# A change to a kernel

A Trainium2 kernel in raw Bass. Each change is traced through the code before it is run; then its result is given, and at the end why.

## The inputs

From the reference program:

~~~python
kernel_name = 'mk_conv_attn_hybrid_d2_conv_nchw128_r4_6133c3'
~~~

The reference program's inputs, by name, type and shape:

~~~text
x: float32 [16, 32, 56, 56]
L0_conv_w2: float32 [32, 32, 1, 3]
L0_conv_p6w: float32 [1, 32, 7, 1]
L0_conv_w7: float32 [32, 1, 1, 5]
L0_conv_w8: float32 [32, 1, 5, 5]
L0_conv_p9w: float32 [1, 1, 7, 32]
L1_attn_Wq: float32 [32, 32]
L1_attn_bq: float32 [32]
L1_attn_Wk: float32 [32, 32]
L1_attn_bk: float32 [32]
L1_attn_Wv: float32 [32, 32]
L1_attn_bv: float32 [32]
L1_ffn_router_w: float32 [32, 8]
L1_ffn_router_b: float32 [8]
L1_ffn_expert_w: float32 [8, 32, 32]
L1_ffn_expert_b: float32 [8, 32]
~~~

## The kernel

This version passes the check below. Parts that the changes do not touch are left out, as marked.

~~~python
import math
from contextlib import ExitStack
from typing import NamedTuple
import numpy as np
import concourse.bass as bass
from concourse import mybir
F32 = mybir.dt.float32
F16 = mybir.dt.float16
ALU = mybir.AluOpType
ACT = mybir.ActivationFunctionType
AX = mybir.AxisListType
N, C, H, W = 16, 32, 56, 56
P = 128
G = P // C
NG = N // G
T = H * W
TILE = 448
NT = T // TILE
# ... lines 19 to 24 left out
XW, XTOP, XLEFT = W + 6, 4, 6
XLEN = (H + 2 * XTOP) * XW + 12
XS_LEN = XLEN - 2 * (G - 1)
YW, YTOP, YLEFT = W + 4, 3, 2
YLEN = (H + 2 * YTOP) * YW + 8
YS_LEN = (H + YTOP) * YW + 4
GR = 2 * XW
ORDER_0, ORDER = 15, 55
ORDER_F = 29
class Ahead(NamedTuple):
# ... lines 35 to 44 left out
    w_in: object
    w_zero: object
# ... lines 47 to 57 left out
def newton_rsqrt(link, eng, r, v, t):
    link(eng.tensor_tensor(t, r, r, ALU.mult))
    link(eng.tensor_tensor(t, t, v, ALU.mult))
    link(eng.tensor_scalar(t, t, -0.5, 1.5, ALU.mult, ALU.add))
    return link(eng.tensor_tensor(r, r, t, ALU.mult))
# ... lines 63 to 81 left out
def finish_tensors(nc, ctx):
    def sb(name, shape, dt=F32):
        return ctx.enter_context(nc.sbuf_tensor("fi_" + name, shape, dt))
    def sem(name):
        return ctx.enter_context(nc.semaphore("fi_" + name))
    return Ahead(sb("ident", [P, P]), sb("ident16", [P, P], F16), sb("rev", [P, E]), sb("wv", [P, C + 1]),
                 sb("wv0", [P, C + 1]), sb("wz", [P, WZ]), sb("wz0", [P, WZ]), sb("wz16", [P, WZ], F16),
                 sb("SUMS", [P, 2, NC * P]), sb("RES", [P, 2, NC, C]), sem("w_in"), sem("w_zero"), sem("w_step"),
                 sem("w_ready"), [sem(f"sums_in{b}") for b in range(2)], [sem(f"res_in{b}") for b in range(2)])
def prepare(nc, x, wts, scr):
    with ExitStack() as ctx:
# ... lines 93 to 96 left out
        def sem(name):
            return ctx.enter_context(nc.semaphore(name))
# ... lines 99 to 116 left out
        Xp = sb("Xp", [P, XLEN])
        T2 = sb("T2", [P, YLEN])
        TT = sb("TT", [P, 2, 4 * G, P])
        stacks = sb("stacks", [P, G * XS_LEN])
        XS = stacks[:].rearrange("p (n l) -> p n l", n=G)
        stacks2 = sb("stacks2", [P, G * YS_LEN])
        T2S = stacks2[:].rearrange("p (n l) -> p n l", n=G)
        XI = T2[:, 0:T]
# ... lines 125 to 128 left out
        TK, XH = sb("TK", [P, NC, C]), sb("XH", [P, NC, C])
        YU, KS = sb("YU", [P, NC * P], F16), sb("KS", [P, T], F16)
        first = token_places(TK[:], XH[:], YU[:], KS[:])
        own = [first]
# ... lines 133 to 137 left out
                                    v[:, NC * C:NC * C + NC * P // 2].bitcast(F16),
                                    v[:, NC * C + NC * P // 2:size].bitcast(F16)))
        stats = sb("stats", [P, NT, 6])
        mv = sb("mv", [P, 2])
        var, rs, tmp1 = sb("var", [P, 1]), sb("rs", [P, 1]), sb("tmp1", [P, 1])
        gsb, gT = sb("gsb", [P, G * P]), sb("gT", [P, G * P])
        adder = sb("adder", [P, P])
        lhs10 = sb("lhs10", [P, 2, G, C])
        lsum, lvar, lrs, ltmp = (sb(n, [P, NC]) for n in ("lsum", "lvar", "lrs", "ltmp"))
        psA = ps("psA", [P, 2, 512])
# ... lines 148 to 161 stand in the diff
        def image(name, r):
            return scr[name][bass.ds(r, 1)].rearrange("a p f -> (a p) f")
# ... lines 164 to 176 stand in the diff
        def yrows(ap, row, col, rows=TR):
            a = row * YW + col
            return ap[..., a:a + rows * YW].rearrange("p (r w) -> p r w", w=YW)[:, :, 0:W]
        @block.sync
        def _(sp):
            def load(g):
                sp.dma_start(XI, x_g[bass.ds(g, 1)].rearrange("a p t -> (a p) t")).then_inc(x_in, 16)
            load(0)
            for dst, name in ((ident, "ident"), (ident16, "ident16"), (eye4, "eye4"), (w8s, "w8s"), (w8e, "w8e"),
                              (w7e, "w7e")):
                sp.dma_start(dst[:], wts[name]).then_inc(w_in, 16)
            sp.dma_start(p6[:], wts["p6"]).then_inc(w_in, 16)
            sp.dma_start(p9[:].rearrange("p a c -> p (a c)"), wts["p9"]).then_inc(w_in, 16)
            sp.wait_ge(w_zero, 1)
            sp.dma_start(lhs2[0:C, 0, :], wts["w2t"][0]).then_inc(w_in, 16)
            sp.dma_start(lhs2[C:2 * C, 0, :], wts["w2t"][2]).then_inc(w_in, 16)
            sp.dma_start(lhs2[0:C, 1, :], wts["w2t"][1]).then_inc(w_in, 16)
            sp.dma_start(wqk[1:C, :, :], wts["wqk"][1:C, :].rearrange("p (a c) -> p a c", a=2)).then_inc(w_in, 16)
            sp.dma_start(wqk[0:1, :, :], wts["bqk"].rearrange("p (a c) -> p a c", a=2)).then_inc(w_in, 16)
            sp.dma_start(wqk0[1:C, :, :], wts["wqk"][0:1, :].broadcast_to([C - 1, 2 * C]).rearrange(
# ... lines 197 to 203 stand in the diff
                sp.wait_ge(val_ready, r + 1)
                sp.dma_start(image("val", r), z.XH.rearrange("p k c -> p (k c)")).then_inc(val_out, 16)
                if n + 1 < G and not alone:
                    if n == 0:
# ... lines 208 to 256 stand in the diff
                    for n in range(G):
                        last = nc.tensor.matmul(psA[C * n:C * n + C, i % 2, 0:TILE], lhs2[:, j, :],
                                                xrows(XS[:, n], XTOP + TR * i, XLEFT - 1 + j),
                                                start=(j == 0), stop=(j == 1))
# ... lines 261 to 289 stand in the diff
                            w, v = lhs8[:, j, :], xrows(XS[:, n], TR * i + 2 * j, 2)
                        else:
                            w, v = lhs10[:, j - 5, n, :], yrows(T2S[:, n], TR * i + YTOP * (6 - j), YLEFT)
                        last = nc.tensor.matmul(o, w, v, start=(j == 0), stop=(j == 6))
                    if j == 6:
                        last.then_inc(conv5_full, 1)
                    if j < len(beside):
                        part, *args = beside[j]
                        part(*args)
            def turn_output(g):
                pe.wait_ge(x1_ready, g * NT + NT)
                for k in range(NT):
                    u = G * NT + k
                    pe.wait_ge(t_free, g * TSETS + u - 1)
                    for q in range(min(G, NC - G * k)):
                        a = (G * k + q) * P
                        last = nc.tensor.transpose(psT[:, u % 2, q * P:(q + 1) * P], X1[:, a:a + P], ident[:])
                    last.then_inc(t_full, 1)
            def turn_keys(m, n, s, z=first):
                if s == 0:
                    pe.wait_ge(y16_ready, m * G + n + 1)
                if s == 0 and z is not first:
# ... lines 312 to 319 left out
            def queries(m, n, i, z=first):
# ... lines 321 to 324 left out
                nc.tensor.matmul(psQ[:, (KSETS + i) % 3, 0:TILE], mstack[:], z.KS[:, i * TILE:(i + 1) * TILE],
                                 start=True, stop=True).then_inc(q_full, 1)
            def step(g, new, old, more):
                m = g - 1
                def keys_of(n):
                    return [(turn_keys, m, n, s) for s in range(KSETS)] if old else []
                def queries_of(n):
                    return [(queries, m, n, i) for i in range(NT)] if old else []
                def run(parts):
                    for part, *args in parts:
                        part(*args)
                if not new:
                    for n in range(G):
                        for s in range(KSETS):
                            turn_keys(m, n, s, own[n])
# ... lines 340 to 368 stand in the diff
                    turn_output(g)
# ... lines 370 to 376 stand in the diff
                act.wait_ge(conv3_full, g * NT + i + 1)
                nc.scalar.activation(yrows(T2[:], YTOP + TR * i, YLEFT),
# ... lines 379 to 397 stand in the diff
                if n >= 1 and z is first:
                    act.wait_ge(us_out, m * G * 16 + n * 16)
                act.wait_ge(xh_ready, m * G + n + 1)
                for s in (0, 2):
                    nc.scalar.activation(z.Y16[:, :, s, :], z.XH, ACT.Copy).then_inc(y_high, 1)
            def keys(m, n, z=first):
                for s in range(KSETS):
                    a = 8 * s * P
                    w = min(8 * P, T - a)
                    act.wait_ge(k_full, (m * G + n) * KSETS + s + 1)
                    nc.scalar.activation(z.KS[:, a:a + w], psQ[:, s % 3].bitcast(F16)[:, 0:w], ACT.Copy).then_inc(ks_ready, 1)
            def query_high(m, n, tiles=range(NT), z=first):
                for i in tiles:
                    act.wait_ge(q_full, (m * G + n) * NT + i + 1)
                    nc.scalar.activation(z.US[:, i * TILE:(i + 1) * TILE], psQ[:, (KSETS + i) % 3, 0:TILE],
                                         ACT.Copy).then_inc(u_hi, 1)
            def step(g, new, old, more):
                m = g - 1
                if old and not new:
# ... lines 417 to 422 stand in the diff
                            high_parts(m, n, own[n])
                        if n >= 1:
                            query_high(m, n - 1, z=own[n - 1])
                    return
                if old:
# ... lines 428 to 477 stand in the diff
                if new:
                    act.wait_ge(conv5_full, g * NT + NT)
                    tm4 = TM.rearrange("p (n k c) -> p n k c", n=G, k=NC)
                    for k in range(NT):
                        u = G * NT + k
                        q = min(G, NC - G * k)
                        act.wait_ge(t_full, g * TSETS + u + 1)
                        v = psT[:, u % 2, 0:q * P].rearrange("p (q n c) -> p n q c", n=G, c=C)
                        nc.scalar.activation(TK[:, G * k:G * k + q, :], v[:, 0], ACT.Copy)
                        nc.scalar.activation(tm4[:, 1:G, G * k:G * k + q, :], v[:, 1:G], ACT.Copy).then_inc(t_free, 1)
                if old:
                    act.wait_ge(ks_out, m * G * 16 + G * 16)
# ... lines 490 to 496 stand in the diff
                if old:
                    for n in range(G):
# ... lines 499 to 505 stand in the diff
            base = [0]
            def mark(ins):
                done[0] += 1
                return ins.then_inc(order, 1)
            def settled():
                dve.wait_ge(order, base[0] + done[0])
            def link(ins):
                mark(ins)
                settled()
            nc.vector.memset(lhs2[:], 0.0)
            nc.vector.memset(wqk[:], 0.0)
            nc.vector.memset(wqk0[:], 0.0).then_inc(w_zero, 1)
            nc.vector.memset(Xp[:], 0.0)
            nc.vector.memset(X1[:, T:NC * P], 0.0)
            nc.vector.memset(lhs10[:], 0.0).then_inc(w_zero, 1)
            dve.wait_ge(w_zero, 2)
            dve.wait_ge(w_in, 16 * NW)
# ... lines 523 to 535 left out
            last.then_inc(w_dve, 1)
            dve.wait_ge(w_pe, 1)
            link(nc.vector.tensor_scalar(mfull[:], psG[:, 0:P], 1.0 / math.sqrt(C), None, ALU.mult))
# ... lines 539 to 543 left out
            nc.vector.memset(tmp1[:], 0.0).then_inc(w_dve, 1)
            x3 = X1[:, 0:T].rearrange("p (r w) -> p r w", w=W)
            xi3 = XI.rearrange("p (r w) -> p r w", w=W)
            def statistics(g):
                dve.wait_ge(x_in, g * 16 + 16)
# ... lines 549 to 553 left out
                nc.vector.tensor_scalar(var[:], mv[:, 1:2], GN_EPS, None, ALU.add).then_inc(stat_var, 1)
            def normalise(g):
                dve.wait_ge(stat_std, g + 1)
                link(nc.vector.reciprocal(rs[:], rs[:]))
                newton_rsqrt(link, nc.vector, rs[:], var[:], tmp1[:])
                nc.vector.tensor_scalar(xrows(Xp[:], XTOP, XLEFT, H), xi3, mv[:, 0:1], rs[:],
                                        ALU.subtract, ALU.mult).then_inc(xp_ready, 1)
            def taps5(rows):
                for i in rows:
                    link(nc.vector.scalar_tensor_tensor(out=x3, in0=xrows(Xp[:], 2 * i, 10, H), scalar=w8e[:, i:i + 1],
                                                        in1=x3, op0=ALU.mult, op1=ALU.add))
            def per_token(a):
                return a[:].unsqueeze(2).broadcast_to([P, NC, C])
            def token_norm(m, n, fill, z=first):
                r = m * G + n
                if n == 0 or z is not first:
                    dve.wait_ge(t_free, m * TSETS + TSETS)
                else:
                    dve.wait_ge(tk_in, m * (G - 1) * 16 + n * 16)
                link(nc.vector.tensor_reduce(lsum[:], z.TK, AX.X, ALU.add))
                link(nc.vector.tensor_scalar(lsum[:], lsum[:], 1.0 / C, None, ALU.mult))
                if n >= 1 and z is first:
                    dve.wait_ge(val_out, m * G * 16 + n * 16)
                nc.vector.tensor_tensor(z.XH, z.TK, per_token(lsum), ALU.subtract).then_inc(tm_cen, 1)
                if fill:
                    taps5(fill)
                dve.wait_ge(tm_sq, r + 1)
                link(nc.vector.tensor_reduce(lvar[:], z.SQ, AX.X, ALU.add))
                nc.vector.tensor_scalar(lvar[:], lvar[:], 1.0 / C, LN_EPS, ALU.mult, ALU.add).then_inc(tm_var, 1)
                dve.wait_ge(tm_std, r + 1)
                link(nc.vector.reciprocal(lrs[:], lrs[:]))
                newton_rsqrt(link, nc.vector, lrs[:], lvar[:], ltmp[:])
                nc.vector.tensor_tensor(z.XH, z.XH, per_token(lrs), ALU.mult).then_inc(xh_ready, 1)
                dve.wait_ge(xh_ready, r + 1)
                dve.wait_ge(y_high, r * 2 + 1)
                link(nc.vector.tensor_tensor(z.Y16[:, :, 1, :], z.XH, z.Y16[:, :, 0, :], ALU.subtract))
                link(nc.vector.tensor_copy(z.Y16[:, :, 3, :], z.Y16[:, :, 1, :]))
                dve.wait_ge(y_high, r * 2 + 2)
                nc.vector.memset(z.Y16[:, :, :, 0:1], 1.0).then_inc(y16_ready, 1)
                dve.wait_ge(res_ready, r + 1)
                nc.vector.memset(z.XH[:, :, 0:1], 1.0).then_inc(val_ready, 1)
            def query_low(m, n, z=first):
# ... lines 596 to 599 left out
            def taps_row(rows):
                for i in rows:
                    last = nc.vector.scalar_tensor_tensor(out=x3, in0=yrows(T2[:], YTOP, i, H), scalar=w7e[:, i:i + 1],
# ... lines 603 to 607 left out
            def mixing(g):
                dve.wait_ge(gram_done, g * 2 * G + 2 * G)
                nc.vector.tensor_copy(gsb[:], psG[:]).then_inc(gram_out, 1)
# ... lines 611 to 613 left out
                for s in range(G):
                    for i, t in ((0, s), (1, G - 1 - s)):
                        if i == 0 or s < G - 1:
                            v = psT[C * s:C * s + C, 1 - i].rearrange("p (n s c) -> p s n c", n=G, s=G)[:, t]
                            last = nc.vector.tensor_tensor(lhs10[C * s:C * s + C, i], v, p69[C * s:C * s + C, i].unsqueeze(
                                1).broadcast_to([C, G, C]), ALU.mult)
                last.then_inc(lhs10_ready, 1)
            def step(g, new, old, more):
                m = g - 1
                if old:
                    base[0] = FIRST + (g - 1) * ORDER if new else base[0] + done[0]
                done[0] = 0
                def add(tiles):
                    for i in tiles:
                        dve.wait_ge(conv5_full, g * NT + i + 1)
                        v = X1[:, i * TILE:(i + 1) * TILE]
                        nc.vector.tensor_tensor(v, psA[:, (NT + i) % 2, 0:TILE], v, ALU.add).then_inc(x1_ready, 1)
                if old and not new:
                    for n in range(G + 1):
                        if n < G:
                            token_norm(m, n, (), own[n])
# ... lines 635 to 642 stand in the diff
                        dve.wait_ge(t_full, g * TSETS)
                    nc.vector.scalar_tensor_tensor(out=x3, in0=xrows(Xp[:], 0, 10, H), scalar=w8e[:, 0:1], in1=xi3,
                                                   op0=ALU.mult, op1=ALU.add).then_inc(xi_used, 1)
                    dve.wait_ge(xi_used, g + 1)
                    inside, end = YTOP * YW + YLEFT, (YTOP + H - 1) * YW + YLEFT + W
                    nc.vector.memset(T2[:, 0:inside], 0.0)
                    nc.vector.memset(T2[:, inside + W:inside + W + (H - 1) * YW].rearrange(
# ... lines 650 to 658 stand in the diff
                    dve.wait_ge(t2_ready, g * NT + NT)
                    taps_row((0, 1))
                if old:
                    query_low(m, 1)
                    token_norm(m, 2, ())
                if new:
                    mixing(g)
                    taps_row((2, 3, 4))
                    dve.wait_ge(taps_done, g + 1)
# ... lines 668 to 670 left out
                if new:
                    add((1,))
                if old:
                    token_norm(m, 3, ())
                if new:
                    add((2,))
                    if more:
                        statistics(g + 1)
                    add((3,))
                    if more:
                        normalise(g + 1)
                    add((4,))
                if old:
                    query_low(m, 3)
                if new:
                    add((5, 6))
                if old:
                    dve.wait_ge(val_out, m * G * 16 + G * 16)
                if more:
                    assert done[0] == (ORDER if old else ORDER_0), done[0]
            statistics(0)
# ... lines 692 to 698 stand in the diff
            return ctx.enter_context(nc.sbuf_tensor("at_" + name, shape, dt))
        def ps(name, shape, dt=F32):
            return ctx.enter_context(nc.psum_tensor("at_" + name, shape, dt))
        def sem(name):
            return ctx.enter_context(nc.semaphore("at_" + name))
        B = 3
        HALF = P // 2
        NF = NC - 1
        TF = NF * P
        QUADS = NF // G
        STEPS = NT * QUADS + 1
        SU = 2 * STEPS
        XPAIRS = 2 * STEPS
        AHEAD = 6
        PRS = 6
        LOADS = 6
        KS, US, UH = sb("KS", [P, B, T], F16), sb("US", [P, B, T], F16), sb("UH", [P, B, T], F16)
# ... lines 716 to 728 left out
        k_in = [sem(f"k_in{b}") for b in range(B)]
        names = "c_in s_full p_ready p_used v_full x_full x_done negm_ready mrow_ready m_in o_ready order"
        (c_in, s_full, p_ready, p_used, v_full, x_full, x_done, negm_ready, mrow_ready, m_in, o_ready,
         order) = map(sem, names.split())
        o_out = [sem(f"o_out{b}") for b in range(B)]
# ... lines 734 to 736 left out
        def place(m, pair):
# ... lines 738 to 742 left out
        def pairs_of(n, s):
            m, first = (n + 1, 2 * (s + AHEAD)) if s + AHEAD < STEPS else (n + 2, 2 * (s + AHEAD - STEPS))
            return [(m, first), (m, first + 1)] if m < N else []
# ... lines 746 to 748 left out
        def _(sp):
# ... lines 750 to 764 left out
            def store(n):
                sp.wait_ge(o_ready, n * NT + NT)
                sp.dma_start(scr["sums"][n], O[:, n % B]).then_inc(o_out[n % B], 16)
            def finish_weights():
                sp.wait_ge(fin.w_zero, 1)
                sp.dma_start(fin.ident[:], wts["ident"]).then_inc(fin.w_in, 16)
                sp.dma_start(fin.ident16[:], wts["ident16"]).then_inc(fin.w_in, 16)
                sp.dma_start(fin.rev[:], wts["rev"]).then_inc(fin.w_in, 16)
                for dst, dst0, w, b, n in ((fin.wv, fin.wv0, "Wv", "bv", C), (fin.wz, fin.wz0, "wz", "bz", WZ)):
                    for s in range(G):
                        sp.dma_start(dst[C * s + 1:C * s + C, 0:n], wts[w][1:C, :]).then_inc(fin.w_in, 16)
                        sp.dma_start(dst[C * s:C * s + 1, 0:n], wts[b]).then_inc(fin.w_in, 16)
                        sp.dma_start(dst0[C * s + 1:C * s + C, 0:n], wts[w][0:1, :].broadcast_to([C - 1, n])).then_inc(
                            fin.w_in, 16)
# ... lines 779 to 787 left out
            for n in range(N):
# ... lines 789 to 793 left out
                store(n)
# ... lines 795 to 800 left out
        def _(pe):
# ... lines 802 to 818 left out
            def maxima(m, pair):
                b, at = m % B, place(m, pair)
# ... lines 821 to 918 left out
        def _(pool):
            for t in (fin.wv, fin.wv0, fin.wz, fin.wz0):
                nc.gpsimd.memset(t[:], 0.0)
            nc.gpsimd.memset(fin.SUMS[:, :, T:NC * P], 1.0).then_inc(fin.w_zero, 1)
            pool.wait_ge(fin.w_zero, 1)
            pool.wait_ge(fin.w_in, 16 * FI_LOADS)
# ... lines 925 to 935 left out
        def _(dve):
            def maxima(m, pair):
                at = place(m, pair)
# ... lines 939 to 946 left out
            def max_parts(m):
                dve.wait_ge(x_done, place(m, XPAIRS - 1) + 2)
# ... lines 949 to 963 left out
            def step(n, s):
                pairs = pairs_of(n, s)
                if turns(n, s):
                    max_parts(n + 1)
                    dve.wait_ge(negm_ready, 2 * n + 4)
                if pairs:
                    maxima(*pairs[0])
                if turns(n, s):
                    max_halves(n + 1)
                if pairs:
                    maxima(*pairs[1])
            for pair in range(XPAIRS):
                maxima(0, pair)
            for s in range(STEPS - AHEAD, STEPS):
                step(-1, s)
            for n in range(N):
                for s in range(STEPS):
                    step(n, s)
def finish(nc, scr, out, fin):
    with ExitStack() as ctx:
# ... lines 984 to 987 left out
        def sem(name):
            return ctx.enter_context(nc.semaphore("fi_" + name))
# ... lines 990 to 1001 left out
        XH, SQ = sb("XH", [P, NC, C]), sb("SQ", [P, NC, C])
# ... lines 1003 to 1014 left out
        (o_full, o_done, t1_ready, t1_cen, t1_sq, t1_var, t1_std, xh_ready, z_high, z16_ready, k_full, zs_ready,
         l_full, lg_ready, gap_ready, gap_exp, gates_ready, e_full, we_ready, half_folded, folded, set_done, out_ready,
         order) = map(sem, names.split())
        out_done = [sem(f"out_done{b}") for b in range(2)]
# ... lines 1019 to 1023 left out
        def steps(eng, step):
            for n in range(FIRST):
                step(n, n % TURN, n // 2)
            with eng.Fori(0, (N - TURN) // TURN) as i:
                for n in range(FIRST, FIRST + TURN):
                    step(i * TURN + n, n % TURN, i * 2 + n // 2)
            for n in range(N - 1, N + 1):
                step(n, n % TURN, n // 2)
# ... lines 1032 to 1034 left out
        def _(sp):
# ... lines 1036 to 1044 left out
            def store(n, b):
                o = out[bass.ds(n, 1)].rearrange("a c h w -> (a c) (h w)")
                full = QSETS - 1
                sp.wait_ge(out_ready, n + 1)
                for q in range(G):
                    sp.dma_start(o[:, 0:full * G * P].rearrange("c (k q p) -> c k q p", q=G, p=P)[:, :, q],
                                 OUT[C * q:C * q + C, b, 0:full * P].rearrange("c (k p) -> c k p", p=P)).then_inc(
                                     out_done[b], 16)
                sp.dma_start(o[:, full * G * P:T], OUT[0:C, b, full * P:full * P + LAST]).then_inc(out_done[b], 16)
            def step(n, c, r):
                b = c % 2
                if beyond(n, 0) and (not isinstance(n, int) or n + 1 < N):
                    load(n + 1, 1 - b)
                if beyond(n, 1):
                    store(n - 2, b)
            steps(sp, step)
            store(N - 1, 1)
# ... lines 1062 to 1064 left out
        def _(pe):
# ... lines 1066 to 1113 left out
            def step(n, c, r):
                b = c % 2
                m, mb, mc = n - 1, 1 - b, (c - 1) % TURN
                old = beyond(n, 0)
                new = not isinstance(n, int) or n < N
                more = not isinstance(n, int) or n + 1 < N
                if more:
                    project(n + 1, mb, r + b, (0,))
                if old:
                    experts(m, mb, (2, 3, 4))
                if more:
                    project(n + 1, mb, r + b, (1,))
                if old:
                    experts(m, mb, (5, 6))
                if new:
                    pe.wait_ge(z16_ready, n + 1)
                    pe.wait_ge(z_high, n * 2 + 2)
                for s in range(KSETS):
                    if new:
                        turn_tokens(n, s)
                    if old:
                        experts(m, mb, (s + 7,))
                if new:
                    router(n, b)
                if old:
                    experts(m, mb, (11, 12))
                if new:
                    experts(n, b, (0, 1))
                if old:
                    sums(m, mc)
            pe.wait_ge(fin.w_ready, 1)
            project(0, 0, 0, (0, 1))
            steps(pe, step)
        @block.scalar
        def _(act):
# ... lines 1149 to 1155 left out
            def step(n, c, r):
                b = c % 2
                if not isinstance(n, int) or n < N:
                    act.wait_ge(t1_cen, n + 1)
                    nc.scalar.activation(SQ[:], XH[:], ACT.Square).then_inc(t1_sq, 1)
                    act.wait_ge(t1_var, n + 1)
                    nc.scalar.activation(lrs[:], lvar[:], ACT.Sqrt).then_inc(t1_std, 1)
                if beyond(n, 1):
                    to_image(n - 2, b, r - 1)
                if not isinstance(n, int) or n < N:
                    act.wait_ge(xh_ready, n + 1)
                    if beyond(n, 0):
                        act.wait_ge(k_full, n * KSETS)
                    for s in (0, 2):
                        nc.scalar.activation(Z16[:, :, s, :], XH[:], ACT.Copy).then_inc(z_high, 1)
                    for s in range(KSETS):
                        a = 8 * s * P
                        w = min(8 * P, TP - a)
                        act.wait_ge(k_full, n * KSETS + s + 1)
                        if s == 0 and beyond(n, 1):
                            act.wait_ge(e_full, n * NU - NU)
                        nc.scalar.activation(ZS[:, b, a:a + w], psK[:, s % 2, 0:w], ACT.Copy).then_inc(zs_ready, 1)
                    act.wait_ge(l_full, n + 1)
                    nc.scalar.activation(LG[:].rearrange("p k e -> p (k e)"), psL, ACT.Copy).then_inc(lg_ready, 1)
                    act.wait_ge(gap_ready, n + 1)
                    nc.scalar.activation(g2[:], gap[:], ACT.Exp).then_inc(gap_exp, 1)
            steps(act, step)
            to_image(N - 1, 1, (N - 1) // 2)
        @block.gpsimd
        def _(pool):
# ... lines 1186 to 1193 left out
            def step(n, c, r):
                b = c % 2
                if beyond(n, 0):
                    for s in range(QSETS + 1):
                        if s < QSETS:
                            pool.wait_ge(we_ready, n * NU - NU + min(2 * s + 2, NU))
                            fold(s, E // 2).then_inc(half_folded, 1)
                        if s >= 1:
                            pool.wait_ge(half_folded, n * QSETS - QSETS + s)
                            fold(s - 1, E // 4).then_inc(folded, 1)
                if not isinstance(n, int) or n + 1 < N:
                    residual(n + 1, (c + 1) % TURN, r + b)
            residual(0, 0, 0)
            steps(pool, step)
        @block.vector
        def _(dve):
# ... lines 1210 to 1244 left out
            def step(n, c, r):
                b = c % 2
                new = not isinstance(n, int) or n < N
                m, mb = (n - 1, 1 - b) if beyond(n, 0) else (None, None)
                if not new:
# ... lines 1250 to 1319 left out
            steps(dve, step)
# ... lines 1321 to 1355 left out
~~~

## The check

Each version is built for the chip and then run in the instruction-level simulator with its race detector on. The run must end, and the outputs must be finite and agree with the reference within bounds. A version can fail by a data race, a semaphore race, a deadlock, NaN or inf, wrong values, a read of memory that it has not written, or a refusal by the build. The simulator fills memory that was never written with NaN and refuses most reads of bytes that still belong to an earlier tile.

## Change 1, to the kernel above

~~~diff
--- before.py
+++ after.py
@@ -148,14 +148,15 @@
         psT = ps("psT", [P, 2, 512])
         psG = ps("psG", [P, 512])
         psQ = ps("psQ", [P, 3, 512])
-        names = ("w_in w_zero w_dve w_pe x_in xi_used t2_zero xp_ready xs_in stat_var stat_std conv3_full conv5_full "
-                 "q_full t2_ready t2s_in t_full t_free gram_done lhs10_ready x1_ready tok_out tk_in tm_cen tm_sq tm_var "
+        names = ("w_in w_zero w_dve w_pe x_in xi_used t2_zero xp_ready stat_var stat_std conv3_full conv5_full "
+                 "q_full t2_ready t_full t_free gram_done lhs10_ready x1_ready tok_out tk_in tm_cen tm_sq tm_var "
                  "tm_std taps_done gram_out gram_sum xh_ready y_high res_ready res_out val_ready val_out y16_ready k_full ks_ready ks_out u_hi "
                  "u_ready us_out order")
-        (w_in, w_zero, w_dve, w_pe, x_in, xi_used, t2_zero, xp_ready, xs_in, stat_var, stat_std, conv3_full, conv5_full,
-         q_full, t2_ready, t2s_in, t_full, t_free, gram_done, lhs10_ready, x1_ready, tok_out, tk_in, tm_cen, tm_sq,
+        (w_in, w_zero, w_dve, w_pe, x_in, xi_used, t2_zero, xp_ready, stat_var, stat_std, conv3_full, conv5_full,
+         q_full, t2_ready, t_full, t_free, gram_done, lhs10_ready, x1_ready, tok_out, tk_in, tm_cen, tm_sq,
          tm_var, tm_std, taps_done, gram_out, gram_sum, xh_ready, y_high, res_ready, res_out, val_ready, val_out, y16_ready, k_full, ks_ready, ks_out,
          u_hi, u_ready, us_out, order) = map(sem, names.split())
+        xs_in, t2s_in = ([sem(f"{s}{h}") for h in range(2)] for s in ("xs_in", "t2s_in"))
         block = ctx.enter_context(nc.Block())
         x_g = x.rearrange("(g n) c h w -> g (n c) (h w)", n=G)
         tok_g = scr["tokens"].rearrange("(g n) p f -> g p n f", n=G)
@@ -164,13 +165,14 @@
         NW = 14
         KSETS = 4
         TSETS = G * NT + NT
-        HALVES = (range(0, 4), range(4, NT))
-        def steps(eng, step):
-            step(0, True, False, True)
-            with eng.Fori(0, NG - 2) as i:
-                step(i + 1, True, True, True)
-            step(NG - 1, True, True, False)
-            step(NG, False, True, False)
+        HALVES = (range(0, 3), range(3, NT))
+        XS_CUT, YS_CUT = 32 * XW, 23 * YW
+        STRIPS = 16 * G * G
+        def steps(step):
+            for g in range(NG + 1):
+                step(g, g < NG, g >= 1, g + 1 < NG)
+        def turned_set(n, h, k):
+            return G * len(HALVES[0]) * h + n * len(HALVES[h]) + k - HALVES[h][0]
         def xrows(ap, row, col, rows=TR):
             a = row * XW + col
             return ap[..., a:a + rows * XW].rearrange("p (r w) -> p r w", w=XW)[:, :, 0:W]
@@ -197,7 +199,23 @@
                 "p (a c) -> p a c", a=2)).then_inc(w_in, 16)
             def load_tokens(r):
                 sp.dma_start(TK[:].rearrange("p k c -> p (k c)"), image("tokens", r)).then_inc(tk_in, 16)
+            def fill_stacks(g, h):
+                a, z = (0, XS_CUT) if h == 0 else (XS_CUT, XS_LEN)
+                for n in range(G):
+                    for s in range(G):
+                        sp.dma_start(XS[C * s:C * s + C, n, a:z],
+                                     Xp[C * n:C * n + C, 2 * s + a:2 * s + z]).then_inc(xs_in[h], 16)
+            def fill_stacks2(g, h):
+                a, z = (0, YS_CUT) if h == 0 else (YS_CUT, YS_LEN)
+                sp.wait_ge(t2_ready, g * NT + (3 if h == 0 else NT))
+                for n in range(G):
+                    for s in range(G):
+                        sp.dma_start(T2S[C * s:C * s + C, n, a:z],
+                                     T2[C * n:C * n + C, YW * s + a:YW * s + z]).then_inc(t2s_in[h], 16)
             def store(m, n, z=first, alone=False):
+                store_tokens(m, n, z, alone)
+                store_stacks(m, n, z)
+            def store_tokens(m, n, z=first, alone=False):
                 r = m * G + n
                 sp.wait_ge(res_ready, r + 1)
                 sp.dma_start(image("res", r), z.TK.rearrange("p k c -> p (k c)")).then_inc(res_out, 16)
@@ -208,49 +226,55 @@
                         sp.wait_ge(tok_out, m * 16 + 16)
                     sp.wait_ge(res_out, m * G * 16 + (n + 1) * 16)
                     load_tokens(r + 1)
+            def store_stacks(m, n, z=first):
+                r = m * G + n
                 sp.wait_ge(ks_ready, m * G * KSETS + (n + 1) * KSETS)
                 sp.dma_start(image("ks", r), z.KS).then_inc(ks_out, 16)
                 sp.wait_ge(u_ready, m * G * NT + (n + 1) * NT)
                 sp.dma_start(image("us", r), z.US).then_inc(us_out, 16)
             def step(g, new, old, more):
                 m = g - 1
-                if new:
-                    sp.wait_ge(xp_ready, g + 1)
-                    if old:
-                        sp.wait_ge(conv5_full, g * NT)
-                    for n in range(G):
-                        for s in range(G):
-                            sp.dma_start(XS[C * s:C * s + C, n, :],
-                                         Xp[C * n:C * n + C, 2 * s:2 * s + XS_LEN]).then_inc(xs_in, 16)
                 if old and not new:
                     for n in range(G):
                         store(m, n, own[n], True)
                     return
                 if old:
+                    sp.wait_ge(conv5_full, g * NT)
+                    fill_stacks(g, 1)
+                    sp.wait_ge(tok_out, m * 16 + 16)
+                    fill_stacks2(g, 0)
                     store(m, 0)
-                if new:
-                    sp.wait_ge(t2_ready, g * NT + NT)
-                    if old:
-                        sp.wait_ge(tok_out, m * 16 + 16)
-                    for n in range(G):
-                        for s in range(G):
-                            sp.dma_start(T2S[C * s:C * s + C, n, :],
-                                         T2[C * n:C * n + C, YW * s:YW * s + YS_LEN]).then_inc(t2s_in, 16)
+                else:
+                    sp.wait_ge(xp_ready, 1)
+                    fill_stacks(0, 0)
+                    fill_stacks(0, 1)
+                    fill_stacks2(0, 0)
+                fill_stacks2(g, 1)
                 if old:
                     store(m, 1)
-                    store(m, 2)
+                    store_tokens(m, 2)
                 if more:
                     sp.wait_ge(taps_done, g + 1)
-                    sp.wait_ge(t2s_in, g * 16 * G * G + 16 * G * G)
+                    for h in range(2):
+                        sp.wait_ge(t2s_in[h], (g + 1) * STRIPS)
                     load(g + 1)
                 if old:
-                    store(m, 3)
-            steps(sp, step)
+                    store_stacks(m, 2)
+                    store_tokens(m, 3)
+                if more:
+                    sp.wait_ge(xp_ready, g + 2)
+                    sp.wait_ge(conv5_full, g * NT + 4)
+                    fill_stacks(g + 1, 0)
+                if old:
+                    store_stacks(m, 3)
+            steps(step)
             for done in (res_out, val_out, ks_out, us_out):
                 sp.wait_ge(done, N * 16)
         @block.tensor
         def _(pe):
             def conv3(g, i):
+                if i in (0, 3):
+                    pe.wait_ge(xs_in[i // 3], (g + 1) * STRIPS)
                 if i >= 2:
                     pe.wait_ge(t2_ready, g * NT + i - 1)
                 for j in range(2):
@@ -261,29 +285,29 @@
                 last.then_inc(conv3_full, 1)
             def turn_stack(g, n, h):
                 for k in HALVES[h]:
-                    u = n * NT + k
+                    u = turned_set(n, h, k)
                     if u >= 2:
                         pe.wait_ge(t_free, g * TSETS + u - 1)
                     for q in range(G):
                         a = (XTOP + 2 * (G * k + q)) * XW
                         last = nc.tensor.transpose(psT[0:GR, u % 2, q * P:(q + 1) * P], XS[:, n, a:a + GR], ident[:])
                     last.then_inc(t_full, 1)
-            def correlate(g, n, h, beside=()):
-                pe.wait_ge(t_free, g * TSETS + n * NT + HALVES[h][-1] + 1)
+            def correlate(g, n, h):
+                place = (h * G + n) % 2
+                pe.wait_ge(t_free, g * TSETS + turned_set(n, h, HALVES[h][-1]) + 1)
                 for i in range(G * len(HALVES[h])):
                     q = i % G
-                    last = nc.tensor.matmul(psG[C * q:C * q + C, n * P:(n + 1) * P], TT[0:GR, h, i, 0:C],
-                                            TT[0:GR, h, i, :], start=(h == 0 and i < G),
-                                            stop=(h == 1 and i >= G * (len(HALVES[h]) - 1)))
+                    last = nc.tensor.matmul(psG[C * q:C * q + C, n * P:(n + 1) * P], TT[0:GR, place, i, 0:C],
+                                            TT[0:GR, place, i, :], start=(h == 0 and n == 0 and i < G),
+                                            stop=(h == 1 and n == G - 1 and i >= G * (len(HALVES[h]) - 1)))
                     if i == G * len(HALVES[h]) - 1:
                         last.then_inc(gram_done, 1)
-                    if i % G == G - 1 and i // G < len(beside):
-                        part, *args = beside[i // G]
-                        part(*args)
             def conv5(g, i, beside=()):
                 if i >= 2:
                     pe.wait_ge(x1_ready, g * NT + i - 1)
                 for j in range(7):
+                    if j == 5 and i in (0, 2):
+                        pe.wait_ge(t2s_in[i // 2], (g + 1) * STRIPS)
                     for n in range(G):
                         o = psA[C * n:C * n + C, (NT + i) % 2, 0:TILE]
                         if j < 5:
@@ -340,29 +364,26 @@
                         for i in range(NT):
                             queries(m, n, i, own[n])
                     return
-                run(keys_of(0))
-                run(queries_of(0))
+                for h in range(2):
+                    keys, queries_in = keys_of(h), queries_of(h)
+                    for i in ((0, 1, 2), (3, 4, 5, 6))[h]:
+                        conv3(g, i)
+                    turn_stack(g, 0, h)
+                    turn_stack(g, 1, h)
+                    correlate(g, 0, h)
+                    turn_stack(g, 2, h)
+                    correlate(g, 1, h)
+                    run(keys)
+                    turn_stack(g, 3, h)
+                    correlate(g, 2, h)
+                    run(queries_in[0:4])
+                    correlate(g, 3, h)
+                    run(queries_in[4:7])
                 if new:
-                    pe.wait_ge(xs_in, g * 16 * G * G + 16 * G * G)
-                    for i in range(NT):
-                        conv3(g, i)
-                    between = {(0, 1): keys_of(1), (1, 0): queries_of(1)[0:4], (1, 1): queries_of(1)[4:7],
-                               }
-                    turn_stack(g, 0, 0)
-                    turn_stack(g, 0, 1)
-                    for n in range(G):
-                        for h in range(2):
-                            part = between.get((n, h), [])
-                            inside = len(HALVES[h])
-                            correlate(g, n, h, part[0:inside])
-                            run(part[inside:])
-                            if n + 1 < G:
-                                turn_stack(g, n + 1, h)
                     for i in range(2):
                         pe.wait_ge(gram_out, g * 2 + i + 1)
                         nc.tensor.matmul(psT[:, i], adder[:], (gsb, gT)[i][:], start=True, stop=True).then_inc(gram_sum, 1)
                     pe.wait_ge(lhs10_ready, g + 1)
-                    pe.wait_ge(t2s_in, g * 16 * G * G + 16 * G * G)
                     between = {0: keys_of(2), 1: queries_of(2), 4: keys_of(3), 5: queries_of(3)}
                     for i in range(NT):
                         conv5(g, i, between.get(i, ()))
@@ -370,7 +391,7 @@
             pe.wait_ge(w_dve, 1)
             nc.tensor.matmul(psG[:, 0:P], wqkT4[:, 0], wqkT4[:, 1], start=True, stop=True).then_inc(w_pe, 1)
             pe.wait_ge(w_dve, 2)
-            steps(pe, step)
+            steps(step)
         @block.scalar
         def _(act):
             def to_t2(g, i):
@@ -379,19 +400,21 @@
                                      psA[:, i % 2, 0:TILE].rearrange("p (r w) -> p r w", w=W),
                                      ACT.Copy).then_inc(t2_ready, 1)
             def turned(g, n, h):
-                if n >= 1:
-                    act.wait_ge(gram_done, g * 2 * G + 2 * n + h - 1)
+                place = (h * G + n) % 2
+                if h * G + n >= 2:
+                    act.wait_ge(gram_done, g * 2 * G + h * G + n - 1)
                 for k in HALVES[h]:
-                    u = n * NT + k
+                    u = turned_set(n, h, k)
                     a = G * (k - HALVES[h][0])
                     act.wait_ge(t_full, g * TSETS + u + 1)
-                    nc.scalar.activation(TT[0:GR, h, a:a + G, :], psT[0:GR, u % 2].rearrange("p (q s) -> p q s", q=G),
+                    nc.scalar.activation(TT[0:GR, place, a:a + G, :], psT[0:GR, u % 2].rearrange("p (q s) -> p q s", q=G),
                                          ACT.Copy).then_inc(t_free, 1)
             def squares(m, n, z=first):
                 if n >= 1 and z is first:
                     act.wait_ge(ks_out, m * G * 16 + n * 16)
                 act.wait_ge(tm_cen, m * G + n + 1)
                 nc.scalar.activation(z.SQ, z.XH, ACT.Square).then_inc(tm_sq, 1)
+            def deviations(m, n):
                 act.wait_ge(tm_var, m * G + n + 1)
                 nc.scalar.activation(lrs[:], lvar[:], ACT.Sqrt).then_inc(tm_std, 1)
             def high_parts(m, n, z=first):
@@ -417,6 +440,7 @@
                     for n in range(G + 1):
                         if n < G:
                             squares(m, n, own[n])
+                            deviations(m, n)
                         if n >= 1:
                             keys(m, n - 1, own[n - 1])
                         if n < G:
@@ -428,50 +452,37 @@
                     act.wait_ge(t_free, g * TSETS)
                     act.dma_start(tok_g[bass.ds(m, 1), :, 1:G].rearrange("a p n f -> (a p) n f"),
                                   TM.rearrange("p (n f) -> p n f", n=G)[:, 1:G]).then_inc(tok_out, 16)
-                    squares(m, 0)
-                    high_parts(m, 0)
-                    keys(m, 0)
-                    query_high(m, 0)
-                if new:
-                    act.wait_ge(t2_zero, g + 1)
-                    for i in range(NT):
+                act.wait_ge(t2_zero, g + 1)
+                for h in range(2):
+                    for i in ((0, 1, 2), (3, 4, 5, 6))[h]:
                         to_t2(g, i)
-                if new:
-                    turned(g, 0, 0)
-                    turned(g, 0, 1)
-                if old:
-                    squares(m, 1)
-                if new:
-                    turned(g, 1, 0)
-                if old:
-                    high_parts(m, 1)
-                if old:
-                    keys(m, 1)
-                if new:
-                    turned(g, 1, 1)
-                if old:
-                    query_high(m, 1, range(0, 4))
-                if new:
-                    turned(g, 2, 0)
-                if old:
-                    query_high(m, 1, range(4, NT))
-                if new:
-                    turned(g, 2, 1)
+                    if old:
+                        squares(m, h)
+                    turned(g, 0, h)
+                    if old:
+                        deviations(m, h)
+                    turned(g, 1, h)
+                    turned(g, 2, h)
+                    if old:
+                        high_parts(m, h)
+                        keys(m, h)
+                    turned(g, 3, h)
+                    if old:
+                        query_high(m, h)
                 if old:
                     squares(m, 2)
-                if new:
-                    turned(g, 3, 0)
-                    turned(g, 3, 1)
-                if old:
+                    deviations(m, 2)
                     high_parts(m, 2)
                     keys(m, 2)
                     query_high(m, 2)
                     squares(m, 3)
+                    deviations(m, 3)
                     high_parts(m, 3)
-                    keys(m, 3)
                 if more:
                     act.wait_ge(stat_var, g + 2)
                     nc.scalar.activation(rs[:], var[:], ACT.Sqrt).then_inc(stat_std, 1)
+                if old:
+                    keys(m, 3)
                 if old:
                     query_high(m, 3)
                     act.wait_ge(res_out, m * G * 16 + G * 16)
@@ -490,7 +501,7 @@
                     act.wait_ge(us_out, m * G * 16 + G * 16)
             act.wait_ge(stat_var, 1)
             nc.scalar.activation(rs[:], var[:], ACT.Sqrt).then_inc(stat_std, 1)
-            steps(act, step)
+            steps(step)
         @block.gpsimd
         def _(pool):
             def step(g, new, old, more):
@@ -499,7 +510,7 @@
                         pool.wait_ge(xh_ready, (g - 1) * G + n + 1)
                         z = first if new else own[n]
                         nc.gpsimd.tensor_tensor(z.TK, z.TK, z.XH, ALU.add).then_inc(res_ready, 1)
-            steps(pool, step)
+            steps(step)
         @block.vector
         def _(dve):
             done = [0]
@@ -635,8 +646,6 @@
                         if n >= 1:
                             query_low(m, n - 1, own[n - 1])
                     return
-                if old:
-                    token_norm(m, 0, ())
                 if new:
                     dve.wait_ge(xp_ready, g + 1)
                     if old:
@@ -650,9 +659,12 @@
                         "p (r w) -> p r w", w=YW)[:, :, 0:YW - W], 0.0)
                     nc.vector.memset(T2[:, end:YLEN], 0.0).then_inc(t2_zero, 1)
                 if old:
+                    token_norm(m, 0, ())
+                if new:
+                    taps5((1, 2) if old else (1, 2, 3, 4))
+                if old:
                     query_low(m, 0)
-                if new:
-                    taps5((1, 2, 3) if old else (1, 2, 3, 4))
+                    taps5((3,))
                 if old:
                     token_norm(m, 1, (4,) if new else ())
                 if new:
@@ -692,7 +704,7 @@
             normalise(0)
             base[0] = done[0]
             FIRST = done[0] + ORDER_0
-            steps(dve, step)
+            steps(step)
 def attend(nc, wts, scr, fin):
     with ExitStack() as ctx:
         def sb(name, shape, dt=F32):
~~~

### Trace

1. Hunks in order.
 - Semaphores: `xs_in` and `t2s_in` become pairs.
 - `HALVES` is now (0..2, 3..6). New: `XS_CUT` = 32·XW, `YS_CUT` = 23·YW, `STRIPS` = 256, a Python-unrolled `steps`, `turned_set`.
 - SP: stack fills split by half, `store` split into tokens and stacks, half 0 of XS for g+1 filled early.
 - PE: `conv3`, `conv5` and `correlate` take new waits, `TT` places and psG start flags. The step interleaves by half.
 - ACT: `turned`, `squares`/`deviations`, step order.
 - Pool: call only.
 - DVE: `token_norm(m, 0)` after the T2 memsets, `taps5` regrouped.

2. Names. Both the string and the tuple lose `xs_in` and `t2s_in`, and the new line binds two lists of two. All five engines now call `steps(step)`. With NG = 4 it gives (0,T,F,T), (1..2,T,T,T), (3,T,T,F), (4,F,T,F), as before. `finish` has its own `steps(eng, step)`.

3. DVE order count. With old, chained taps were (1,2,3)+(4); now (1,2), (3), (4), still four. Without old, (1,2,3,4), and `taps5((3,))` stands under `if old`. The assertions on 55 and 15 therefore see the same counts.

4. Is XS half 0 complete for its first readers? TR = 448/56 = 8. `conv3` i = 0..2 reads rows 4..27. `turn_stack` k = 0..2 reads to row 4+2·11+2 = 28. Both end below 32·XW. `conv3(g, 3)` reads rows 28..35 and waits `xs_in[1]`. Each half adds 16 DMAs × 16 = 256, matching `(g + 1) * STRIPS`.

5. Does the early `fill_stacks(g + 1, 0)` overwrite bytes that conv5 still reads? SP waits `conv5_full, g * NT + 4`, so i = 0..3 are complete. i = 4, j = 0 starts at row 32, column 2, offset 32·XW+2, past the written range. Half 1 is filled only after `conv5_full, g * NT` in the next step. The source Xp is covered by `xp_ready, g + 2`, and the later half-1 fill follows it on SP. Normalise for g+1 overwrites Xp after add(3), hence after conv5 tile 3, hence after PE's waits on both `xs_in`. The bytes and the order hold.

6. T2S half 0: the strip for s = 3 reads T2 rows 3..25. `t2_ready` of g·7+3 means rows 3..26 are written, and t2_zero precedes ACT's writes. ACT's next tile starts at row 27, so it is disjoint. conv5 i = 0 uses rows 3..10 and 0..7, and i = 1 rows 11..18 and 8..15; both lie below 23. i = 2, j = 5 reads rows 19..26 and waits `t2s_in[1]`. The overwrite is behind `conv5_full, g * NT` and `tok_out, m * 16 + 16`. TM's definition is left out; the tok_out wait still precedes both T2S fills. `load(g + 1)`, which overwrites T2 through XI, waits for both t2s_in halves and taps_done.

7. `turned_set`: h = 0 gives 3n+k = 0..11, h = 1 gives 12+4n+k−3 = 12..27. PE turns n = 0,1,2,3 per half and so does ACT; t_full and t_free counts line up and u%2 alternates, with `t_free ... u - 1` freeing the bank of u−2.

8. The removed `run(keys_of(0))` ahead of conv3 carried a y16_ready wait, which implied that ACT had left psT. Can transposes u = 0,1 of step g meet ACT's reads from `turn_output(g-1)`? `conv3(g, 2)` waits `t2_ready, g * NT + 1`. ACT issues `to_t2(g, 0)` only after `act.wait_ge(t_free, g * TSETS)`. So every earlier psT read is complete before u = 0; that hazard is shut. psA is likewise free, since `turn_output` waited for all of x1_ready.

9. `TT` place: (h·4+n)%2 with 16 sets per place, and half 1 needs exactly 4·4 = 16. For j = h·4+n ≥ 2 ACT waits gram_done of g·8+j−1, which means correlate j−2 is done. For j = 0,1, the awaited t_full follows earlier correlates on PE; the Trainium skill's TensorE page states that matmuls complete in program order.

10. psG: four column groups of 128 now stay open in one bank across both halves. Does a later start clear partial sums? `start=(h == 0 and n == 0 and i < G)` fires once per quadrant q. The Trainium skill's PSUM page says first_mm clears the whole 2 KiB bank on the written quadrant, and that later groups in disjoint columns then overwrite first and accumulate afterwards. n = 1..3 in half 0 find clear bits, and half 1 adds. The single late `stop` has no numerical effect by the same page. Had the old per-n start stayed, sums would be lost; it did not. DVE reads only after gram_done reaches 8. PE had waited for both gram_out of the earlier step, so the bank is free.

11. Deadlock, middle step, half 0.
 - DVE posts t2_zero before `token_norm(m, 0)`, so ACT's `to_t2` can begin.
 - ACT: squares, turned 0, deviations, turned 1,2, high_parts, keys, turned 3, query_high.
 - PE: turns 0,1, correlate 0, turn 2, correlate 1, keys, turn 3, correlate 2, queries 0–3, correlate 3, the rest.
 - turned 2 needs gram_done 1 and turned 3 needs 2, both issued before PE's keys. Keys need y16_ready, which DVE gives after y_high. Queries that need a bank freed rely on query_high and `query_low(m, 0)`, both reachable. The exact psQ waits are in left-out lines.

12. Half 1: `squares(m, 1)` needs ks_out of image 0, from SP's `store(m, 0)`, which needs only half-0 work. `token_norm(m, 1)` gets its tokens from the same store. SP then waits t2_ready of NT, which precedes squares on ACT. No cycle shows.

13. Tail: `squares(m, 3)` needs `store_stacks(m, 2)`, after `load(g + 1)`, which needs taps_done from DVE before `token_norm(m, 3)`. `token_norm(m, 3)` gets tokens and val_out from `store_tokens(m, 2)`, placed before the load. stat_std now comes before `keys(m, 3)`; it waits for statistics(g+1), reachable with conv5 tile 2. SP's xp_ready wait needs normalise, which needs nothing from `store_stacks(m, 3)`. `store_tokens(m, 3)` already precedes that wait, so ACT's res_out wait is met.

14. SQ and lrs: `squares(m, n)` for n = 1,2,3 follows `query_high(m, n-1)`, so PE has finished with KS, and ks_out covers the DMA. `deviations` waits tm_var, which DVE posts after finishing its previous use of lrs. High and low Y16 waits are unchanged.

15. Weighing: nothing traced fails. The riskiest new access is the early write of XS rows 0..31 under running conv5, closed by `sp.wait_ge(conv5_full, g * NT + 4)`; next is the shared psG bank, closed by the single start per quadrant. Residual doubt lies in left-out psQ waits and aliasing. The forecast is a pass.

Verdict before the run: it passes the check (chance of passing: 80 in 100).

### Result

The version passed the check. It also gave the right result on a Trainium2 chip.

## Why change 1 passed

A near version failed with a semaphore race:

~~~text
SemaphoreRace: PE (I-513) waits for semaphore $108 xs_in >= 256, which can be met by SP (I-69) (incremented it to 16), SP (I-70) (incremented it to 32), SP (I-71) (incremented it to 48), SP (I-72) (incremented it to 64), SP (I-73) (incremented it to 80), SP (I-74) (incremented it to 96), SP (I-75) (incremented it to 112), SP (I-76) (incremented it to 128), SP (I-77) (incremented it to 144), SP (I-78) (incremented it to 160), SP (I-79) (incremented it to 176), SP (I-80) (incremented it to 192), SP (I-81) (incremented it to 208), SP (I-82) (incremented it to 224), SP (I-83) (incremented it to 240), SP (I-84) (incremented it to 256) and also by SP (I-78) (incremented it to 160), SP (I-79) (incr [cut]
~~~

From that version to this one (the hunks that bear on the fault; one other is left out):

~~~diff
--- before.py
+++ after.py
@@ -149,12 +149,13 @@
         psG = ps("psG", [P, 512])
         psQ = ps("psQ", [P, 3, 512])
-        names = ("w_in w_zero w_dve w_pe x_in xi_used t2_zero xp_ready xs_in stat_var stat_std conv3_full conv5_full "
-                 "q_full t2_ready t2s_in t_full t_free gram_done lhs10_ready x1_ready tok_out tk_in tm_cen tm_sq tm_var "
+        names = ("w_in w_zero w_dve w_pe x_in xi_used t2_zero xp_ready stat_var stat_std conv3_full conv5_full "
+                 "q_full t2_ready t_full t_free gram_done lhs10_ready x1_ready tok_out tk_in tm_cen tm_sq tm_var "
                  "tm_std taps_done gram_out gram_sum xh_ready y_high res_ready res_out val_ready val_out y16_ready k_full ks_ready ks_out u_hi "
                  "u_ready us_out order")
-        (w_in, w_zero, w_dve, w_pe, x_in, xi_used, t2_zero, xp_ready, xs_in, stat_var, stat_std, conv3_full, conv5_full,
-         q_full, t2_ready, t2s_in, t_full, t_free, gram_done, lhs10_ready, x1_ready, tok_out, tk_in, tm_cen, tm_sq,
+        (w_in, w_zero, w_dve, w_pe, x_in, xi_used, t2_zero, xp_ready, stat_var, stat_std, conv3_full, conv5_full,
+         q_full, t2_ready, t_full, t_free, gram_done, lhs10_ready, x1_ready, tok_out, tk_in, tm_cen, tm_sq,
          tm_var, tm_std, taps_done, gram_out, gram_sum, xh_ready, y_high, res_ready, res_out, val_ready, val_out, y16_ready, k_full, ks_ready, ks_out,
          u_hi, u_ready, us_out, order) = map(sem, names.split())
+        xs_in, t2s_in = ([sem(f"{s}{h}") for h in range(2)] for s in ("xs_in", "t2s_in"))
         block = ctx.enter_context(nc.Block())
         x_g = x.rearrange("(g n) c h w -> g (n c) (h w)", n=G)
@@ -204,5 +205,5 @@
                     for s in range(G):
                         sp.dma_start(XS[C * s:C * s + C, n, a:z],
-                                     Xp[C * n:C * n + C, 2 * s + a:2 * s + z]).then_inc(xs_in, 16)
+                                     Xp[C * n:C * n + C, 2 * s + a:2 * s + z]).then_inc(xs_in[h], 16)
             def fill_stacks2(g, h):
                 a, z = (0, YS_CUT) if h == 0 else (YS_CUT, YS_LEN)
@@ -211,5 +212,5 @@
                     for s in range(G):
                         sp.dma_start(T2S[C * s:C * s + C, n, a:z],
-                                     T2[C * n:C * n + C, YW * s + a:YW * s + z]).then_inc(t2s_in, 16)
+                                     T2[C * n:C * n + C, YW * s + a:YW * s + z]).then_inc(t2s_in[h], 16)
             def store(m, n, z=first, alone=False):
                 store_tokens(m, n, z, alone)
@@ -255,5 +256,6 @@
                 if more:
                     sp.wait_ge(taps_done, g + 1)
-                    sp.wait_ge(t2s_in, (g + 1) * 2 * STRIPS)
+                    for h in range(2):
+                        sp.wait_ge(t2s_in[h], (g + 1) * STRIPS)
                     load(g + 1)
                 if old:
@@ -273,5 +275,5 @@
             def conv3(g, i):
                 if i in (0, 3):
-                    pe.wait_ge(xs_in, (2 * g + 1 + i // 3) * STRIPS)
+                    pe.wait_ge(xs_in[i // 3], (g + 1) * STRIPS)
                 if i >= 2:
                     pe.wait_ge(t2_ready, g * NT + i - 1)
@@ -306,5 +308,5 @@
                 for j in range(7):
                     if j == 5 and i in (0, 2):
-                        pe.wait_ge(t2s_in, (2 * g + 1 + i // 2) * STRIPS)
+                        pe.wait_ge(t2s_in[i // 2], (g + 1) * STRIPS)
                     for n in range(G):
                         o = psA[C * n:C * n + C, (NT + i) % 2, 0:TILE]
~~~

The place most easily broken is the pair of fills in flight together. In the first step SP issues `fill_stacks(0, 0)` and `fill_stacks(0, 1)` with nothing between, 16 DMAs each.

The near version gave both halves one `xs_in`, and PE waited for `(2 * g + 1 + i // 3) * STRIPS`, which is 256 at g = 0, i = 0. Its message lists I-69 to I-84 (16 × 16 = 256), then a second set starting at I-78, cut off. Likely I-69 to I-84 are half 0 and the second set includes half-1 DMAs, so 256 did not prove that half 0 had landed. The message says that the wait can be met by more than one set of increments. The Trainium skill's DMA page gives the rule behind it: completion is not FIFO per issuing engine, and two DMAs in flight on one semaphore can pass a wait early.

Here `.then_inc(xs_in[h], 16)` and `pe.wait_ge(xs_in[i // 3], (g + 1) * STRIPS)` make 256 mean all 16 DMAs of that half. `t2s_in[h]` does the same for T2S; its shared form was not named in the printed message.

Across steps the count stays exact: half 0 refills after `conv5_full, g * NT + 4`, half 1 after `conv5_full, g * NT`, both behind PE's earlier waits.

The trace in hindsight. The outcome rests on step 4, which counted 16 DMAs × 16 = 256 per half, and steps 5 and 6, which gave the `conv5_full` waits before each refill. None of them asked whether fills in flight could meet each other's wait, which is the risk the near run exposed; step 15 named the early XS write and psG instead.

Step 10's hazard, a start per n, is absent here: `start=(h == 0 and n == 0 and i < G)`.

The result settles the doubts over the psQ waits (steps 11 and 15) and aliasing (steps 6 and 15) for this run. Those rested on left-out lines; the chip run was also right.

To carry over. When one DMA fill is split into parts that are waited for separately while both can be in flight, check that each part has its own semaphore, and that the increments of its next round are ordered after the wait on the previous one, or after the increments which that wait counted.
